# A change to a kernel

A Trainium2 kernel in raw Bass. Each change is traced through the code before it is run; then its result is given, and at the end why.

## The inputs

From the reference program:

~~~python
kernel_name = 'mk_vit_tower_d2_tok_img512_r4_921aa7'
~~~

The reference program's inputs, by name, type and shape:

~~~text
x: float32 [64, 3, 224, 224]
L0_tok_W: float32 [128, 2352]
L0_tok_b: float32 [128]
L0_tok_class_token: float32 [1, 128]
L0_tok_pos_embed: float32 [65, 128]
L0_attn_W_in: float32 [256, 128]
L0_attn_b_in: float32 [256]
L0_attn_W_out: float32 [128, 128]
L0_attn_b_out: float32 [128]
L0_attn_A: float32 [128]
L0_attn_B: float32 [128]
L0_attn_gamma: float32 [128]
L0_attn_beta: float32 [128]
L0_ffn_router_w: float32 [8, 128]
L0_ffn_router_b: float32 [8]
L0_ffn_fc1_w: float32 [8, 512, 128]
L0_ffn_fc1_b: float32 [8, 512]
L0_ffn_fc2_w: float32 [8, 128, 256]
L0_ffn_fc2_b: float32 [8, 128]
L1_attn_W_Q: float32 [128, 128]
L1_attn_b_Q: float32 [128]
L1_attn_W_K: float32 [128, 128]
L1_attn_b_K: float32 [128]
L1_attn_W_V: float32 [128, 128]
L1_attn_b_V: float32 [128]
L1_attn_W_O: float32 [128, 128]
L1_attn_b_O: float32 [128]
L1_ffn_ln1_g: float32 [128]
L1_ffn_ln1_b: float32 [128]
L1_ffn_Wq: float32 [128, 128]
L1_ffn_bq: float32 [128]
L1_ffn_Wk: float32 [128, 128]
L1_ffn_bk: float32 [128]
L1_ffn_Wv: float32 [128, 128]
L1_ffn_bv: float32 [128]
L1_ffn_Wo: float32 [128, 128]
L1_ffn_bo: float32 [128]
L1_ffn_gate_W: float32 [128, 8]
L1_ffn_gate_b: float32 [8]
L1_ffn_W1: float32 [8, 128, 512]
L1_ffn_b1: float32 [8, 512]
L1_ffn_W2: float32 [8, 512, 128]
L1_ffn_b2: float32 [8, 128]
~~~

## The kernel

This version passes the check below. Parts that the changes do not touch are left out, as marked.

~~~python
from contextlib import ExitStack
import concourse.bass as bass
from concourse import mybir
F32 = mybir.dt.float32
I32 = mybir.dt.int32
BF16 = mybir.dt.bfloat16
ALU = mybir.AluOpType
ACT = mybir.ActivationFunctionType
AX = mybir.AxisListType
D = 128
B = 64
S = 65
NP = S - 1
GI = 8
G = B // GI
GT = GI * S
TP = 104
T = GT // TP
NT = G * T
# ... lines 20 to 24 left out
E = 8
TOP = (2, 1)
ET = 128
NE = tuple(-(-((k * B * S + E * (ET - 1)) // ET) // 8) * 8 for k in TOP)
# ... lines 29 to 31 left out
HALF = GI // 2 * S
CAP = B * S + ET
CHOOSE = (12, 6)
SETTLE = 5
EPS = 1e-5
# ... lines 37 to 51 left out
def build_program(nc, d):
    ctx = ExitStack()
    with ctx:
# ... lines 55 to 58 left out
        ps = ctx.enter_context(nc.psum_tensor("ps", [128, 8, 512], F32))
# ... lines 60 to 77 left out
        slot = sb("slot", [TP, 2, NT], I32)
# ... lines 79 to 82 left out
        chose = sb("chose", [TP, 2, NT, E])
        place = sb("place", [TP, 2, NT])
        largest_is, ranked_id, without, pos = (sb(n, [TP, T, E]) for n in ("largest_is", "ranked_id", "without", "pos"))
        lowest = sb("lowest", [TP, T])
        chosen = sb("chosen", [TP, T + 1, E])
        picked = sb("picked", [TP, 2, T, E])
        next_row = sb("next_row", [TP, E])
# ... lines 90 to 110 left out
        keysM, at = carve(at, D, (2, GI, H, S))
        qT, at = carve(at, D, (2, GT))
        vals, at = carve(at, S, (2, GI, H, HA))
# ... lines 114 to 145 left out
        tokT = sb("tokT", [D, GI, S])
# ... lines 147 to 154 left out
        state = sb("state", [D, GI, S])
# ... lines 156 to 167 left out
        def tok_psum(bank, n=T):
            return ps[0:TP, bank:bank + 2, :].rearrange("p a n -> p (a n)")[:, 0:n * D]\
                .rearrange("p (t d) -> p t d", d=D)
        def tok_tile(bank, t):
            return ps[0:TP, bank + t // 4, t % 4 * D:(t % 4 + 1) * D]
        def feat_tile(bank, t):
            k = t // 3
            return ps[:, bank + k, (t - 3 * k) * TP:(t - 3 * k + 1) * TP]
# ... lines 176 to 211 left out
        def stand(eng, sem_, value):
            eng.wait_ge(sem_, value)
            eng.sem_inc(s_stood, 1)
# ... lines 215 to 219 left out
        def norm_means(dve, q, count):
            stats, mv = q["tiles"][0:2]
            stand(dve, q["stats_ready"], count)
# ... lines 223 to 228 left out
        def norm_spread(pool, q, count, eps=None):
            _, mv, spread, rstd = q["tiles"]
            stand(pool, q["mean_ready"], count)
            if eps is None:
                ins = pool.tensor_scalar(spread[:, :], mv[:, :, 1], EPS, None, ALU.add)
            else:
                ins = pool.tensor_tensor(spread[:, :], mv[:, :, 1], eps[:, :], ALU.add)
            ins.then_inc(q["spread_ready"], 1)
            pool.wait_ge(q["spread_ready"], count)
            pool.tensor_tensor(rstd[:, :], spread[:, :], halves[:, :], ALU.pow).then_inc(q["rstd_ready"], 1)
        def norm_apply(dve, q, dst, src, count, r=None):
# ... lines 240 to 244 left out
            for t in range(T):
                last = dve.tensor_scalar(dst[:, t, :], src[:, t, :], mv[:, t, 0:1], rstd[:, t:t + 1],
                                         ALU.subtract, ALU.mult)
            return last
        rs = [{n: sem(f"route{k}_{n}") for n in ("step", "chose", "ranked", "settled")} for k in range(2)]
        s_gap = sem("logit_gaps_ready")
        s_exp = sem("exponentials_ready")
        s_tiles = sem("expert_tiles_ready")
        def steps(eng, emit, first, inner, last):
            for i in range(first[0], first[1]):
                emit(i, i % 2)
            a = first[1]
            with eng.Fori(0, inner // 2) as k:
                for j in range(2):
                    emit(2 * k + (a + j), (a + j) % 2)
            for i in range(a + inner, last):
# ... lines 261 to 267 stand in the diff
                if g >= 2:
                    sp.wait_ge(p1["patch_mm"], g - 1)
                for k, (a, b) in enumerate(PARTS):
                    sp.dma_start(xs[:, par, a:b, :], d["xa"][g, :, a:b, :]).then_inc(x_in[par][k], 16)
                sp.dma_start(xs[0:KR, par, KF, :], d["xr"][g]).then_inc(x_in[par][2], 16)
            emit(0)
            emit(1)
            with sp.Fori(0, 3) as k:
                for par in range(2):
                    g = 2 * k + (2 + par)
                    sp.wait_ge(p1["patch_mm"], g - 1)
# ... lines 279 to 283 left out
        def out_tiles(a, b):
            bank, first = (7, 0) if a < 4 else (6, 4)
            return ps[0:TP, bank, (a - first) * D:(b - first) * D].rearrange("p (t d) -> p t d", d=D)
        def p1_tensor(pe):
# ... lines 288 to 301 left out
            def project(g):
                pe.wait_ge(q["normT_ready"], g + 1)
                pe.wait_ge(q["h_saved"], g + 1)
                for m, bank in ((M_Z, 2), (M_G, 4)):
                    for k, (o, n) in enumerate(SPLIT):
                        last = pe.matmul(ps[:, bank + k, 0:n], mats[:, m, :], xT[:, o:o + n], start=True, stop=True)
                last.then_inc(q["zg_mm"], 1)
            def project_out(g):
                pe.wait_ge(q["state_ready"], GI * g + GI)
# ... lines 311 to 316 left out
            def turn_router(g):
# ... lines 318 to 320 left out
                after(pe, rs[0]["settled"], SETTLE * (g - 1) + 2 if not isinstance(g, int) or g else 0)
# ... lines 322 to 332 left out
            def emit(i, par):
                use = i // 2 + 1 if isinstance(i, int) else None
                full = has(i, 0, G)
                def chunks(a, b):
                    for c in range(a, b):
                        rows_n = 128 if c < KF else KR
                        last = pe.matmul(ps[:, par, :], wp[0:rows_n, c, :], xs[0:rows_n, par, c, :],
                                         start=(c == 0), stop=(c == KF))
                    return last
                def loaded(k):
                    per = 32 if k == 2 else 16
                    if use is not None:
                        pe.wait_ge(x_in[par][k], per * use)
                    else:
                        pe.wait_ge(x_in[par][k], (i - par) * (per // 2) + per)
# ... lines 348 to 359 stand in the diff
                    chunks(5, 6)
                    loaded(1)
                    chunks(6, 10)
                if has(i, 1, G + 1):
                    turn_norm(i - 1)
                if full:
                    chunks(10, 12)
                    loaded(2)
                if has(i, 1, G + 1):
                    project(i - 1)
                if full:
                    chunks(12, 19).then_inc(q["patch_mm"], 1)
# ... lines 372 to 374 left out
                if has(i, 1, G + 1):
                    project_out(i - 1)
                if has(i, 3, G + 3):
                    pe.wait_ge(q["gate_ready"], up_to(i))
                    rank(pe, 0, i - 3, 5)
            steps(pe, emit, P1_FIRST, P1_INNER, P1_LAST)
        def p1_scalar(act):
            q = p1
            def emit(i, par):
                if has(i, 1, G + 1):
                    g = i - 1
                    act.wait_ge(q["tok_turned"], g + 1)
                    act.activation(h_tok[:, bass.ts(g, T), :], tok_psum(2), ACT.Copy).then_inc(q["h_saved"], 1)
                if has(i, 3, G + 3):
# ... lines 389 to 394 left out
                    last = act.activation(xf_all[:, bass.ts(g, T), :], xf[:, :, :], ACT.Copy)
                    last.then_inc(q["xfT_kept"], 1)
                if has(i, 1, G + 1):
# ... lines 398 to 409 left out
            steps(act, emit, P1_FIRST, P1_INNER, P1_LAST)
        def shrink(dve, g):
            q = p1
            n = SHRINK * g
            def then(ins, k):
                ins.then_inc(q["shrink_step"], 1)
                dve.wait_ge(q["shrink_step"], n + k)
            then(dve.tensor_reduce(largest[:, :], y[:, :, :], AX.X, ALU.max, apply_absolute_value=True), 1)
            then(dve.tensor_scalar(largest[:, :], largest[:, :], 1.0, None, ALU.max), 2)
            then(dve.reciprocal(shrunk[:, :], largest[:, :]), 3)
            dve.tensor_tensor(y[:, :, :], y[:, :, :], shrunk[:, :].unsqueeze(2).broadcast_to([TP, T, D]), ALU.mult)
            dve.tensor_scalar(limit[:, :], shrunk[:, :], 2.0 ** 64, 1e12, ALU.mult, ALU.min)
            then(dve.scalar_tensor_tensor(out=eps_shrunk[:, :], in0=shrunk[:, :], scalar=EPS, in1=shrunk[:, :],
                                          op0=ALU.mult, op1=ALU.mult), 4)
            dve.tensor_tensor(limit2[:, :], limit[:, :], limit[:, :], ALU.mult)
            then(dve.tensor_scalar(eps_shrunk2[:, :], eps_shrunk[:, :], 1e-30, None, ALU.max), 5)
        def judge(dve, g):
            q = p1
            mv, rstd = norm_tiles[1][1], norm_tiles[1][3]
            n = SHRINK * g
            dve.wait_ge(n_out["rstd_ready"], 2 * g + 1)
            dve.scalar_tensor_tensor(out=in_range[:, :], in0=mv[:, :, 1], scalar=float(D), in1=limit2[:, :],
                                     op0=ALU.mult, op1=ALU.is_lt).then_inc(q["shrink_step"], 1)
# ... lines 433 to 439 stand in the diff
                dve.wait_ge(q["patch_mm"], g + 1)
                after(dve, q["tok_turned"], g)
                dve.scalar_tensor_tensor(out=tokT[:, :, 1:S],
                                         in0=ps[:, par, :].rearrange("p (a s) -> p a s", s=NP),
                                         scalar=cols[:, C_TOKB:C_TOKB + 1],
                                         in1=posT[:, 1:S].unsqueeze(1).broadcast_to([D, GI, NP]),
                                         op0=ALU.add, op1=ALU.mult).then_inc(q["patch_read"], 1)
            def emit(i, par):
                has1, has2, has3 = has(i, 1, G + 1), has(i, 2, G + 2), has(i, 3, G + 3)
                if has1:
# ... lines 450 to 455 stand in the diff
                    dve.wait_ge(q["xb_ready"], g + 1)
                    for a, b in ((0, 4), (4, 5)):
                        last = dve.tensor_tensor(y[:, a:b, :], out_tiles(a, b), xb[:, a:b, :], ALU.add)
                    last.then_inc(q["out_read"], 1)
                    dve.wait_ge(q["out_read"], g + 1)
                    shrink(dve, g)
                    norm_stats(dve, n_out, y, 2 * g + 1)
                if has1:
                    g = i - 1
                    after(dve, q["norm_turned"], g)
                    after(dve, q["xb_ready"], g)
                    norm_apply(dve, n_in, xn[:, 0], h_tok[:, bass.ts(g, T), :], g + 1).then_inc(q["norm_ready"], 1)
                if has3:
                    g = i - 3
                    dve.wait_ge(q["logit_mm"], g + 1)
                    dve.tensor_tensor(logits[:, bass.ts(g, T), :],
                                      ps[0:TP, 6, 256:256 + T * E].rearrange("p (t e) -> p t e", e=E),
                                      route_b[:, 0:1, :].broadcast_to([TP, T, E]), ALU.add)\
                       .then_inc(q["logit_ready"], 1)
                if has2:
# ... lines 476 to 481 left out
                    dve.tensor_tensor(y[:, :, :], xf[:, :, :],
                                      rows[:, R_GAMMA:R_GAMMA + 1, :].broadcast_to([TP, T, D]), ALU.mult)\
# ... lines 484 to 486 left out
                    ht = h_tok[:, bass.ts(g, T), :]
                    dve.tensor_tensor(ht, y[:, :, :], hb[:, :, :], ALU.add).then_inc(q["h_ready"], 1)
                    stand(dve, q["h_ready"], g + 1)
                    norm_stats(dve, n_out, ht, 2 * g + 2)
                if has3:
                    stand(dve, q["logit_ready"], i - 2)
                if has1:
                    g = i - 1
                    dve.wait_ge(q["zg_mm"], g + 1)
                    for k, (o, n) in enumerate(SPLIT):
                        dve.tensor_scalar(bz[:, o:o + n], ps[:, 2 + k, 0:n], cols[:, C_BZ:C_BZ + 1],
                                          cols[:, C_B:C_B + 1], ALU.add, ALU.mult)
                    dve.wait_ge(q["gate_ready"], g + 1)
                    dve.tensor_scalar(ga[:, :], gate[:, :], cols[:, C_A:C_A + 1], None, ALU.mult)\
# ... lines 501 to 503 left out
                    for b in range(GI):
                        if b == READ_AT and has(i, 0, G):
                            read_patches(i, par)
                        prev = state[:, (b - 1) % GI, :]
                        if b:
                            dve.wait_ge(q["state_ready"], GI * g + b)
                        dve.tensor_tensor(carried[:, :], ga[:, b * S:(b + 1) * S], prev, ALU.mult)\
                           .then_inc(q["carry_ready"], 1)
                        if has3 and 2 * b < CHOOSE[0]:
                            choose(dve, 0, i - 3, 2 * b)
                        dve.wait_ge(q["carry_ready"], GI * g + b + 1)
                        dve.tensor_tensor(state[:, b, :], carried[:, :], bz[:, b * S:(b + 1) * S], ALU.add)\
                           .then_inc(q["state_ready"], 1)
                        if has3 and 2 * b < CHOOSE[0]:
                            choose(dve, 0, i - 3, 2 * b + 1)
                elif has(i, 0, G):
                    read_patches(i, par)
                elif has3:
                    for k in range(CHOOSE[0]):
                        choose(dve, 0, i - 3, k)
# ... lines 524 to 531 stand in the diff
            dve.tensor_copy(next_row[:, :], regions[:, :])
            dve.tensor_copy(maskb[:, :], maskf[:, :])
            dve.tensor_tensor(tokT[:, 0, 0:1], cols[:, C_CLS:C_CLS + 1], posT[:, 0:1], ALU.mult).then_inc(s_const, 1)
            dve.wait_ge(s_const, 1)
            dve.tensor_copy(tokT[:, 1:GI, 0:1], tokT[:, 0:1, 0:1].broadcast_to([D, GI - 1, 1])).then_inc(s_const, 1)
            dve.wait_ge(s_const, 2)
            steps(dve, emit, P1_FIRST, P1_INNER, P1_LAST)
        def p1_gpsimd(pool):
            q = p1
            def emit(i, par):
                if has(i, 1, G + 1):
                    norm_spread(pool, n_in, i)
                if has(i, 4, G + 4):
                    pool.wait_ge(q["xfT_kept"], i - 3)
                    scatter(pool, 0, i - 4, 0)
                if has(i, 2, G + 2):
                    norm_spread(pool, n_out, 2 * (i - 2) + 1, eps_shrunk2)
                if has(i, 1, G + 1):
# ... lines 550 to 552 left out
                    pool.tensor_tensor(xb[:, :, :], xn[:, 0], rows[:, R_BOUT:R_BOUT + 1, :].broadcast_to([TP, T, D]),
                                       ALU.add).then_inc(q["xb_ready"], 1)
                if has(i, 2, G + 2):
                    norm_spread(pool, n_out, 2 * (i - 2) + 2)
                if has(i, 1, G + 1):
                    g = i - 1
                    after(pool, q["h_ready"], g)
                    pool.tensor_tensor(hb[:, :, :], h_tok[:, bass.ts(g, T), :],
                                       rows[:, R_BETA:R_BETA + 1, :].broadcast_to([TP, T, D]),
                                       ALU.add).then_inc(q["hb_ready"], 1)
                if has(i, 4, G + 4):
# ... lines 564 to 566 left out
        def wide(v, n):
            return v.unsqueeze(2).broadcast_to([TP, n, E])
        def choose(dve, layer, g, k):
            q = rs[layer]
            ts = bass.ts(g, T)
            lg = logits[:, ts, :]
            if k:
                (stand if layer == 1 and k == 5 else after)(dve, q["chose"], CHOOSE[layer] * g + k)
            n, of = (0, lg) if k < 5 else (1, without[:, :, :])
            step = k if k < 5 else k - 6
            if k == CHOOSE[layer] - 1:
                both = chose[:, 0, ts, :], chose[:, 1, ts, :]
                if layer == 0:
                    ins = dve.tensor_tensor(chosen[:, 0:T, :], *both, ALU.add)
                else:
                    ins = dve.tensor_copy(chosen[:, 0:T, :], both[0])
            elif k == 5:
                ins = dve.scalar_tensor_tensor(out=without[:, :, :], in0=chose[:, 0, ts, :], scalar=-3e38, in1=lg,
                                               op0=ALU.mult, op1=ALU.add)
            elif step == 0:
                ins = dve.tensor_reduce(top[:, n, ts], of, AX.X, ALU.max)
            elif step == 1:
                ins = dve.tensor_tensor(largest_is[:, :, :], of, wide(top[:, n, ts], T), ALU.is_equal)
            elif step == 2:
                ins = dve.scalar_tensor_tensor(out=ranked_id[:, :, :], in0=largest_is[:, :, :], scalar=-64.0,
                                               in1=ids[:, :].unsqueeze(1).broadcast_to([TP, T, E]),
                                               op0=ALU.mult, op1=ALU.add)
            elif step == 3:
                ins = dve.tensor_reduce(lowest[:, :], ranked_id[:, :, :], AX.X, ALU.min)
            else:
                ins = dve.tensor_tensor(chose[:, n, ts, :], ranked_id[:, :, :], wide(lowest[:, :], T), ALU.is_equal)
            ins.then_inc(q["chose"], 1)
        def rank(pe, layer, g, bank):
            q = rs[layer]
            pe.wait_ge(q["chose"], CHOOSE[layer] * (g + 1))
            pe.matmul(ps[0:TP, bank, 0:(T + 1) * E], later[:, :], chosen[:, :, :].rearrange("p t e -> p (t e)"),
                      start=True, stop=False)
            for t in range(T):
# ... lines 605 to 627 stand in the diff
                pool.indirect_dma_start(out=d["slots"],
                                        out_offset=bass.IndirectOffsetOnAxis(ap=slot[:, k, t:t + 1], axis=0),
                                        in_=xf_all[:, t, :], in_offset=None).then_inc(s_scattered, 16)
        def route_vector(dve, layer):
            q = rs[layer]
            K, N = TOP[layer], NE[layer]
            count = [0]
            def then(ins):
                count[0] += 1
                ins.then_inc(q["step"], 1)
                dve.wait_ge(q["step"], count[0])
            dve.wait_ge(q["settled"], SETTLE * G)
# ... lines 640 to 643 left out
            dve.tensor_copy(tail_row[:, :], next_row[0:1, :])
            then(dve.tensor_tensor(re[4], next_row[:, :], regions[:, :], ALU.subtract))
            then(dve.tensor_scalar(counted_i[:, 0, :], re[4], float(ET - 1), None, ALU.add))
            then(dve.tensor_single_scalar(counted_i[:, 1, :], counted_i[:, 0, :], ET.bit_length() - 1,
                                          ALU.arith_shift_right))
            then(dve.tensor_copy(re[0], counted_i[:, 1, :]))
            then(dve.tensor_tensor_scan(re[1], ones[:, 0:E], re[0], 0.0, ALU.mult, ALU.add))
            ends = re[1][0:1, 0:E - 1].unsqueeze(1).broadcast_to([1, N, E - 1])
            then(dve.tensor_tensor(past[:, 0:N, 0:E - 1], ends,
                                   tile_no[:, 0:N].unsqueeze(2).broadcast_to([1, N, E - 1]), ALU.is_le))
            dve.tensor_tensor(past2[:, 0:N, 0:E - 1], past[:, 0:N, 0:E - 1],
                              re[0][0:1, 0:E - 1].unsqueeze(1).broadcast_to([1, N, E - 1]), ALU.mult)
            then(dve.tensor_reduce(past_n[:, 0, 0:N], past[:, 0:N, 0:E - 1], AX.X, ALU.add))
            dve.tensor_copy(tile_expert[:, 0:N], past_n[:, 0, 0:N])
            then(dve.tensor_reduce(past_n[:, 1, 0:N], past2[:, 0:N, 0:E - 1], AX.X, ALU.add))
            then(dve.tensor_tensor(past_n[:, 2, 0:N], tile_no[:, 0:N], past_n[:, 1, 0:N], ALU.subtract))
            then(dve.tensor_scalar(past_n[:, 3, 0:N], past_n[:, 2, 0:N], float(ET), None, ALU.mult))
            then(dve.scalar_tensor_tensor(out=past_n[:, 1, 0:N], in0=past_n[:, 0, 0:N], scalar=float(CAP),
                                          in1=past_n[:, 3, 0:N], op0=ALU.mult, op1=ALU.add))
            dve.tensor_tensor(tile_row[:, 0:N], past_n[:, 1, 0:N],
                              next_row[0:1, E - 1:E].broadcast_to([1, N]), ALU.min).then_inc(s_tiles, 1)
            then(dve.tensor_tensor(re[2], re[1], re[0], ALU.subtract))
            then(dve.scalar_tensor_tensor(out=re[3], in0=re[2], scalar=float(ET), in1=regions[:, :],
                                          op0=ALU.mult, op1=ALU.subtract))
            for k in range(K):
                then(dve.tensor_tensor(rt[0], chose[:, k, :, :], re[3].unsqueeze(1).broadcast_to([TP, NT, E]), ALU.mult))
                then(dve.tensor_reduce(rv[k], rt[0], AX.X, ALU.add))
                then(dve.tensor_tensor(result_slot[:, k, :], place[:, k, :], rv[k], ALU.add))
            dve.wait_ge(s_exp, layer + 1)
            if layer == 0:
                then(dve.tensor_scalar(rv[6], rv[5], 1.0, None, ALU.add))
                then(dve.reciprocal(weight[:, 0, :], rv[6]))
                then(dve.tensor_tensor(weight[:, 1, :], rv[5], weight[:, 0, :], ALU.mult))
            else:
                then(dve.tensor_reduce(rv[6], rt[4], AX.X, ALU.add))
                then(dve.reciprocal(weight[:, 0, :], rv[6]))
# ... lines 680 to 686 left out
        def route_sync(sp, layer):
            sp.wait_ge(s_tiles, layer + 1)
            sp.wait_ge(s_zero, 1)
            for e in range(E):
                row = sp.value_load(tail_row[0:1, e:e + 1], min_val=e * CAP, max_val=e * CAP + B * S)
                sp.dma_start(d["slots"][bass.ds(row, ET), :], zeros[:, :]).then_inc(s_tails, 16)
# ... lines 693 to 699 left out
        def tiles(eng, emit, layer, start):
            N = NE[layer]
# ... lines 702 to 714 left out
        def expert_of(eng, t):
            return eng.value_load(tile_expert[0:1, bass.ds(t, 1)], min_val=0, max_val=E - 1)
        def experts_sync(sp, layer):
            q = ex
            base = NE[0] * layer
            N = NE[layer]
            up = d[f"up{layer}"]
            results = d[f"results{layer}"]
            def fetch(t, r):
                e = expert_of(sp, t)
                after(sp, q["hid_ready"], t + (base - RING + 1))
                sp.dma_start(up_w[:, r, :], up[bass.ds(e, 1)].squeeze(0)).then_inc(tile_in[r], 16)
            def store(t, r):
                sp.wait_ge(q["out_ready"], t + (base + PACK))
                sp.dma_start(results[bass.ds(t * ET, PACK * ET), :].rearrange("(n p) d -> p n d", p=ET),
# ... lines 730 to 745 left out
        def experts_gpsimd(pool, layer):
            base = NE[0] * layer
            def fetch(t, r):
                row = pool.value_load(tile_row[0:1, bass.ds(t, 1)], min_val=0, max_val=E * CAP - ET)
                after(pool, ex["rows_turned"], t + (base - RING + 1))
                pool.dma_start(rows_in[:, r, :], d["slots"][bass.ds(row, ET), :]).then_inc(rows_at[r], 16)
# ... lines 752 to 756 left out
        def experts_tensor(pe, layer):
# ... lines 758 to 764 left out
            def up(t, r):
# ... lines 766 to 768 left out
                for f in range(4):
                    bank, at = (2 * (f // 2), f % 2) if layer == 0 else (0, f)
                    last = pe.matmul(ps[:, bank + r % 2, at * ET:(at + 1) * ET], up_w[:, r, f * D:(f + 1) * D],
                                     rowsT[:, r % 2, :], start=True, stop=True)
                last.then_inc(q["up_mm"], 1)
            def down(t, r, e):
                pe.wait_ge(q["hid_ready"], t + (base + 1))
                after(pe, q["out_ready"], t + (base - 1))
                for c in range(U):
                    last = pe.matmul(ps[:, 4 + r % 2, 0:D], hid[:, r % 2, c, :],
                                     down_w[:, bass.ds(e, 1), c, :].squeeze(1), start=(c == 0), stop=(c == U - 1))
# ... lines 780 to 812 left out
        def experts_vector(dve, layer):
            q = ex
            base = NE[0] * layer
            def emit(t, r):
# ... lines 817 to 820 left out
                if layer == 0 and within(t + 1, layer):
                    n, r1 = t + 1, (r + 1) % RING
                    dve.wait_ge(q["silu_ready"], n + 1)
                    for c in range(2):
                        last = dve.scalar_tensor_tensor(
                            out=hid[:, r1 % 2, c, :], in0=ps[:, 2 + r1 % 2, c * ET:(c + 1) * ET],
                            scalar=up_w[:, r1, 4 * D + 2 + c:4 * D + 3 + c],
                            in1=silu_h[:, r1 % 2, c * ET:(c + 1) * ET], op0=ALU.add, op1=ALU.mult)
                    last.then_inc(q["hid_ready"], 1)
                if within(t, layer):
# ... lines 831 to 833 left out
                    dve.tensor_tensor(rows_out[:, r, :], ps[:, 4 + r % 2, 0:D],
                                      bias2[:, bass.ds(expert_of(dve, t), 1), :].squeeze(1), ALU.add).then_inc(q["out_ready"], 1)
# ... lines 836 to 839 left out
        def gather(pool, layer, dst, index, signal):
            pool.indirect_dma_start(out=dst, out_offset=None, in_=d[f"results{layer}"],
                                    in_offset=bass.IndirectOffsetOnAxis(ap=index, axis=0)).then_inc(signal, 16)
# ... lines 843 to 847 left out
        def last_vector(dve):
            for g in range(G):
                dve.wait_ge(rows_at[g], 16 * (sum(NE) // RING + T))
                for t in range(g * T, (g + 1) * T):
                    last = dve.scalar_tensor_tensor(out=h_tok[:, t, :], in0=got_all[:, t, :],
                                                    scalar=weight[:, 0, t:t + 1], in1=h_tok[:, t, :],
                                                    op0=ALU.mult, op1=ALU.add)
                last.then_inc(s_last, 1)
        def last_sync(sp):
            for g in range(G):
                sp.wait_ge(s_last, g + 1)
                sp.dma_start(d["out"][:, g * T:(g + 1) * T, :], h_tok[:, g * T:(g + 1) * T, :]).then_inc(s_out, 16)
            sp.wait_ge(s_out, 16 * G)
# ... lines 861 to 866 stand in the diff
               ("stats_ready mean_ready spread_ready rstd_ready norm_ready keysM_ready scores_mm peak_ready "
                "diff_ready prob_ready turn_mm probT_ready av_mm rden_ready o_ready o_turned outT_ready "
                "last_turned last_kept combined index_ready pool_ready y_ready y2_ready ones_ready t_ready t_kept").split()}
        at_["full"] = {j: sem(f"full_{j}") for j in JOBS if j != "gr"}
        at_["empty"] = {j: sem(f"empty_{j}") for j in JOBS if j != "gr"}
        at_["tiles"] = norm_tiles[0]
        fin = {n: sem("fin_" + n) for n in ("stats_ready", "mean_ready", "spread_ready", "rstd_ready")}
        fin["tiles"] = norm_tiles[1]
        def job_group(i, j):
            return i + 1 if j[0] in "tkqv" else i - {"g2": 2, "gr": 3}.get(j, 1)
        def job_list(i, layer):
            return [j for j in JOBS if (layer or j[0] != "g") and has(job_group(i, j), 0, G)]
        def job_bank(j):
            return 5 if j[1] == "1" else 7
        def job_before(i, j, layer):
            def same_bank(i):
                return [k for k in job_list(i, layer) if job_bank(k) == job_bank(j)]
# ... lines 884 to 895 left out
        def img(i, m, r):
            n = GI * i + (m + r)
# ... lines 898 to 903 left out
        def attention_tensor(pe, layer):
# ... lines 905 to 907 left out
            def take(i, j):
                before = job_before(i, j, layer)
                if before and before[0] == "gr":
                    pe.wait_ge(rs[1]["settled"], SETTLE * before[1] + 2)
                elif before:
                    pe.wait_ge(q["empty"][before[0]], before[1] + (1 + (L if before[0][0] != "g" else 0)))
            def job(i, j, par):
# ... lines 915 to 917 left out
                if j == "gr":
                    rank(pe, 1, g, job_bank(j))
# ... lines 920 to 923 left out
                if j[0] == "f":
                    if h == 0:
                        pe.wait_ge(q["outT_ready"], GI * (g + (L + 1)))
                    for t in tiles:
                        last = pe.matmul(ps[0:TP, job_bank(j), t % 4 * D:(t % 4 + 1) * D], outT[:, gp, t * TP:(t + 1) * TP],
                                         mats[:, M + 3, :], start=True, stop=True)
                elif j[0] in "tg" and j != "g2":
# ... lines 931 to 933 left out
                    for t in tiles:
                        last = pe.transpose(ps[:, job_bank(j), t % 4 * TP:(t % 4 + 1) * TP], src[:, t, :], ident[0:TP, 0:TP])
                elif j[0] in "kq":
                    if j == "k0":
                        pe.wait_ge(q["empty"]["t1"], g + (L + 1))
                    last = pe.matmul(ps[:, job_bank(j), 0:HALF], mats[:, M + (j[0] == "k"), :], xT[:, half], start=True, stop=True)
                elif j[0] == "v":
                    for a in range(GI // 2):
                        b = h * (GI // 2) + a
                        last = pe.matmul(ps[0:S, job_bank(j), a * D:(a + 1) * D], xT[:, b * S:(b + 1) * S], mats[:, M + 2, :],
                                         start=True, stop=True)
                else:
                    pe.wait_ge(q["empty"]["g1"], g + 1)
                    for t in range(T):
                        last = pe.matmul(ps[0:TP, job_bank(j), t * E:(t + 1) * E], tT[:, t * TP:(t + 1) * TP],
                                         route_w[:, 1, :], start=True, stop=True)
                last.then_inc(q["full"][j], 1)
            def emit(i, par):
                for m in range(GI):
                    ok, n = img(i, m, 1)
                    if ok:
                        p, b = (m + 1) % 2, (m + 1) % GI
                        gp = par if m + 1 < GI else 1 - par
                        g = i if m + 1 < GI else i + 1
                        if b in (0, GI // 2):
                            pe.wait_ge(q["keysM_ready"], 2 * g + (2 * L + (1 if b == 0 else 2)))
                            pe.wait_ge(q["empty"]["q1"], g + (L + 1))
                        after(pe, q["diff_ready"], n + (N0 - 1))
                        for k in range(2):
                            bank = ps[0:S, 2 * p + k, 0:HALF]
                            if layer == 0:
                                pe.matmul(bank, identb[0:S, 0:S], maskb[:, :], start=True, stop=False)
                            last = pe.matmul(bank, qT[:, gp, b * S:(b + 1) * S],
# ... lines 967 to 969 left out
                    ok, n = img(i, m, -1)
                    if ok:
                        p, b = (m - 1) % 2, (m - 1) % GI
# ... lines 973 to 980 left out
                    ok, n = img(i, m, 0)
                    if ok:
# ... lines 983 to 990 left out
                    ok, n = img(i, m, -1)
                    if ok:
# ... lines 993 to 995 left out
                    ok, n = img(i, m, 0)
                    if ok:
# ... lines 998 to 1000 left out
        def attention_scalar(act, layer):
# ... lines 1002 to 1004 left out
            def job(i, j, par):
# ... lines 1006 to 1012 left out
                if j[0] == "t":
                    last = act.activation(xT[:, tok], ps[:, job_bank(j), 0:nt * TP], ACT.Copy)
                elif j[0] == "k":
                    after(act, q["keysM_ready"], 2 * g + 2 * L)
                    last = act.activation(keysT[:, half], ps[:, job_bank(j), 0:HALF], ACT.Identity, bias=cols[:, C + 1:C + 2])
                elif j[0] == "q":
                    last = act.activation(qT[:, gp, half], ps[:, job_bank(j), 0:HALF], ACT.Identity, bias=cols[:, C:C + 1])
                elif j[0] == "v":
                    last = act.activation(vals[:, gp, 4 * h:4 * h + 4, :, 0:DK],
                                          ps[0:S, job_bank(j), :].rearrange("p (a h k) -> p a h k", a=4, h=H), ACT.Copy)
                else:
                    last = act.activation(tT[:, tok], ps[:, job_bank(j), 0:nt * TP], ACT.Copy)
                    if h:
                        act.activation(xf_all[:, bass.ts(g, T), :], xf[:, :, :], ACT.Copy).then_inc(q["t_kept"], 1)
                last.then_inc(q["empty"][j], 1)
            def emit(i, par):
                for m in range(GI):
                    ok, n = img(i, m, 0)
                    if ok:
# ... lines 1032 to 1034 left out
                    ok, n = img(i, m, -1)
                    if ok:
                        gp = par if m else 1 - par
                        b = (m - 1) % GI
# ... lines 1039 to 1043 left out
                    ok, n = img(i, m, 0)
                    if ok:
                        act.wait_ge(q["last_turned"], n + (N0 + 1))
                        act.activation(probT[:, m % 2, H - 1, :], turned(H - 1), ACT.Copy).then_inc(q["last_kept"], 1)
                    ok, n = img(i, m, 1)
                    if ok:
# ... lines 1050 to 1053 left out
                    for j in job_list(i, layer):
                        if job_slot(j) == m and j[0] in "tkqvg" and j not in ("g2", "gr"):
                            job(i, j, par)
            steps(act, emit, AT_FIRST[layer], AT_INNER, AT_LAST[layer])
        def attention_vector(dve, layer):
            q = at_
            L, N0 = G * layer, B * layer
            def combine(g, gp, k):
                dve.wait_ge(got_in[gp], got_count(g, gp))
                after(dve, q["combined"], 2 * g + k)
                for t in range(T):
                    ht = h_tok[:, bass.ds(g * T + t, 1), :].squeeze(1)
                    last = dve.scalar_tensor_tensor(out=ht, in0=got[:, gp, k, t, :],
# ... lines 1067 to 1072 stand in the diff
                for m in range(GI):
                    ok, n = img(i, m, 1)
                    if ok:
                        p = (m + 1) % 2
                        banks = ps[0:S, 2 * p:2 * p + 2, 0:HALF].rearrange("p a (h s) -> p a h s", s=S)
                        dve.wait_ge(q["scores_mm"], n + (N0 + 1))
                        dve.tensor_reduce(peak[:, p, :].rearrange("p (a h) -> p a h", a=2), banks, AX.X, ALU.max)\
                           .then_inc(q["peak_ready"], 1)
                    ok, n = img(i, m, -1)
                    if ok:
# ... lines 1083 to 1088 stand in the diff
                                          rden[:, :].unsqueeze(2).broadcast_to([S, H, DK]), ALU.mult)\
                           .then_inc(q["o_ready"], 1)
                    ok, n = img(i, m, 1)
                    if ok:
                        dve.wait_ge(q["peak_ready"], n + (N0 + 1))
                        after(dve, q["prob_ready"], n + (N0 - 1))
                        dve.tensor_tensor(diff[:, p, :, :].rearrange("p (a h) s -> p a h s", a=2), banks,
                                          peak[:, p, :].rearrange("p (a h) -> p a h", a=2).unsqueeze(3)
                                          .broadcast_to([S, 2, 4, S]), ALU.subtract).then_inc(q["diff_ready"], 1)
                    if m == 0 and nxt:
                        if layer == 0:
                            stand(dve, q["combined"], 2 * i + 4)
                        norm_sums(dve, q, h_tok[:, bass.ts(i + 1, T), :])
                    if m == 1 and nxt:
                        norm_means(dve, q, i + (L + 2))
                    if m == 2 and nxt:
# ... lines 1105 to 1108 left out
                        norm_apply(dve, q, xn[:, gp], h_tok[:, bass.ts(g, T), :], g + (L + 1)).then_inc(q["norm_ready"], 1)
                    if m == 1 and prv:
# ... lines 1111 to 1114 left out
                        for h, (a, b) in enumerate(((0, 4), (4, 5))):
                            dve.wait_ge(q["full"][f"f{h}"], g + (L + 1))
                            dst = h_tok[:, bass.ds(g * T + a, b - a), :] if layer == 0 else y[:, a:b, :]
                            bank = ps[0:TP, job_bank(f"f{h}"), 0:(b - a) * D].rearrange("p (t d) -> p t d", d=D)
                            dve.tensor_tensor(dst, bank, hb[:, a:b, :], ALU.add).then_inc(q["empty"][f"f{h}"], 1)
                    if m == 3 and prv and layer == 1:
                        g = i - 1
                        dve.wait_ge(q["empty"]["f1"], g + (L + 1))
# ... lines 1123 to 1128 left out
                    if nxt:
                        g = i + 1
                        for h, a, b in KEYS.get(m, ()):
                            if a == 0:
                                dve.wait_ge(q["empty"][f"k{h}"], g + (L + 1))
                                after(dve, q["scores_mm"], GI * (g + (L - 1)))
                            for hd in range(a, b):
                                last = dve.tensor_scalar(
                                    keysM[:, gp, 4 * h:4 * h + 4, hd, :],
                                    keysT[:, h * HALF:(h + 1) * HALF].rearrange("p (a s) -> p a s", s=S),
# ... lines 1139 to 1151 stand in the diff
                        g = i - 2
                        dve.wait_ge(q["full"]["g2"], g + 1)
                        dve.tensor_tensor(logits[:, bass.ts(g, T), :],
                                          ps[0:TP, 7, 0:T * E].rearrange("p (t e) -> p t e", e=E),
                                          route_b[:, 1:2, :].broadcast_to([TP, T, E]), ALU.add)\
                           .then_inc(q["empty"]["g2"], 1)
            if layer == 0:
                combine(0, 0, 0)
                combine(0, 0, 1)
            dve.memset(vals[:, :, :, :, DK:HA].rearrange("p a b h k -> p (a b h) k"), 1.0).then_inc(q["ones_ready"], 1)
            dve.wait_ge(q["ones_ready"], layer + 1)
            steps(dve, emit, AT_FIRST[layer], AT_INNER, AT_LAST[layer])
        def attention_gpsimd(pool, layer):
            q = at_
            L, N0 = G * layer, B * layer
            def fetch_results(g, gp):
                after(pool, q["combined"], 2 * g - 2)
                pool.tensor_copy(slot_now[:, gp, :, :], result_slot[:, :, bass.ds(g * T, T)]).then_inc(q["index_ready"], 1)
                stand(pool, q["index_ready"], g + 1)
# ... lines 1171 to 1173 left out
            def emit(i, par):
                if layer == 0 and has(i + 2, 0, G):
                    fetch_results(i + 2, par)
                if has(i - 1, 0, G):
                    g = i - 1
                    gp = 1 - par
                    after(pool, q["empty"]["f1"], g + L)
                    src = h_tok[:, bass.ts(g, T), :] if layer == 0 else xn[:, gp]
                    row = R_BO0 + layer
                    pool.tensor_tensor(hb[:, :, :], src, rows[:, row:row + 1, :].broadcast_to([TP, T, D]),
                                       ALU.add).then_inc(q["pool_ready"], 1)
                if has(i + 1, 0, G):
                    norm_spread(pool, q, i + (L + 2))
                if has(i - 1, 0, G) and layer == 1:
# ... lines 1188 to 1190 left out
                    pool.tensor_tensor(y[:, :, :], xf[:, :, :], rows[:, R_G1:R_G1 + 1, :].broadcast_to([TP, T, D]),
                                       ALU.mult).then_inc(q["y2_ready"], 1)
                    pool.wait_ge(q["y2_ready"], g + 1)
                    pool.tensor_tensor(xf[:, :, :], y[:, :, :], rows[:, R_B1:R_B1 + 1, :].broadcast_to([TP, T, D]),
                                       ALU.add).then_inc(q["t_ready"], 1)
# ... lines 1196 to 1200 left out
            else:
                for i in range(-1, G + 3):
                    emit(i, i % 2)
                    if has(i - 3, 0, G):
# ... lines 1205 to 1267 left out
        def _(dve):
# ... lines 1269 to 1277 left out
            dve.tensor_copy(next_row[:, :], regions[:, :]).then_inc(s_regions, 1)
# ... lines 1279 to 1287 left out
        def _(pool):
# ... lines 1289 to 1302 left out
            pool.wait_ge(s_scattered, 16 * NT * TOP[0])
# ... lines 1304 to 1310 left out
            pool.wait_ge(s_scattered, 16 * NT * sum(TOP))
# ... lines 1312 to 1314 left out
def kernel(**inputs):
# ... lines 1316 to 1320 left out
    x = f["x"].reshape(G, GI, 3, 8, P, 8, P).transpose(0, 2, 4, 6, 1, 3, 5).reshape(G, KF * 128 + KR, GI * NP)
# ... lines 1322 to 1342 left out
    arrays = {
# ... lines 1344 to 1350 left out
        "rows": np.broadcast_to(rows, (TP, NROW, D)),
        "route_w": np.stack([f["L0_ffn_router_w"].T, f["L1_ffn_gate_W"]], 1),
        "route_b": np.broadcast_to(np.stack([f["L0_ffn_router_b"], f["L1_ffn_gate_b"]]), (TP, 2, E)),
        "bias2_0": np.broadcast_to(f["L0_ffn_fc2_b"], (128, E, D)),
        "bias2_1": np.broadcast_to(f["L1_ffn_b2"], (128, E, D)),
        "tile_no": np.arange(max(NE), dtype=np.float32)[None],
        "mask": mask,
        "regions": np.broadcast_to(CAP * np.arange(E, dtype=np.float32), (TP, E)),
        "ids": np.broadcast_to(np.arange(E, dtype=np.float32), (TP, E)),
# ... lines 1360 to 1376 left out
~~~

## The check

Each version is built for the chip and then run in the instruction-level simulator with its race detector on. The run must end, and the outputs must be finite and agree with the reference within bounds. A version can fail by a data race, a semaphore race, a deadlock, NaN or inf, wrong values, a read of memory that it has not written, or a refusal by the build. The simulator fills memory that was never written with NaN and refuses most reads of bytes that still belong to an earlier tile.

## Change 1, to the kernel above

~~~diff
--- before.py
+++ after.py
@@ -261,7 +261,7 @@
                 emit(i, i % 2)
         def has(i, lo, hi):
             return not isinstance(i, int) or lo <= i < hi
-        P1_FIRST, P1_INNER, P1_LAST = (0, 4), 4, G + 3
+        P1_FIRST, P1_INNER, P1_LAST = (0, 4), 4, G + 4
         def p1_sync(sp):
             def emit(g):
                 par = g % 2
@@ -348,12 +348,11 @@
                 if full:
                     after(pe, q["patch_read"], i - 1)
                     loaded(0)
-                    chunks(0, 1)
-                    chunks(1, 2)
+                    chunks(0, 3)
                 if has(i, 3, G + 3):
                     turn_router(i - 3)
                 if full:
-                    chunks(2, 5)
+                    chunks(3, 5)
                 if has(i, 3, G + 3):
                     router(i - 3)
                 if full:
@@ -433,7 +432,7 @@
             dve.wait_ge(q["shrink_step"], n + 6)
             dve.tensor_tensor(kept[:, :], rstd[:, :], in_range[:, :], ALU.mult).then_inc(q["shrink_step"], 1)
             dve.wait_ge(q["shrink_step"], n + SHRINK)
-        READ_AT = 6
+        READ_AT = 3
         def p1_vector(dve):
             q = p1
             def read_patches(g, par):
@@ -450,6 +449,9 @@
                     g = i - 1
                     stand(dve, q["h_saved"], g + 1)
                     norm_stats(dve, n_in, h_tok[:, bass.ts(g, T), :], g + 1)
+                if has(i, 4, G + 4):
+                    for k in range(SETTLE):
+                        settle(dve, 0, i - 4, 5, k)
                 if has2:
                     g = i - 2
                     dve.wait_ge(q["out_mm"], g + 1)
@@ -524,8 +526,6 @@
                 if has2:
                     g = i - 2
                     norm_apply(dve, n_out, xf, h_tok[:, bass.ts(g, T), :], 2 * g + 2).then_inc(q["xf_ready"], 1)
-                if has3:
-                    settle(dve, 0, i - 3, 5)
             dve.wait_ge(s_in, 16 * len(loads))
             dve.memset(state[:, :, :], 0.0)
             dve.memset(chosen[:, T, :], 0.0)
@@ -605,23 +605,25 @@
                 last = pe.matmul(ps[0:TP, bank, (t + 1) * E:(T + 1) * E], ones[:, :],
                                  chosen[:, t:t + 1, :].broadcast_to([TP, T - t, E]), start=False, stop=(t == T - 1))
             last.then_inc(q["ranked"], 1)
-        def settle(dve, layer, g, bank):
+        def settle(dve, layer, g, bank, k):
             q = rs[layer]
-            K, ts, n = TOP[layer], bass.ts(g, T), SETTLE * g
-            def then(ins, k):
-                ins.then_inc(q["settled"], 1)
-                dve.wait_ge(q["settled"], n + k)
-            dve.wait_ge(q["ranked"], g + 1)
-            then(dve.tensor_tensor(pos[:, :, :], ps[0:TP, bank, 0:T * E].rearrange("p (t e) -> p t e", e=E),
-                                   next_row[:, :].unsqueeze(1).broadcast_to([TP, T, E]), ALU.add), 1)
-            dve.tensor_tensor(next_row[:, :], next_row[:, :], ps[0:TP, bank, T * E:(T + 1) * E], ALU.add)\
-               .then_inc(q["settled"], 1)
-            for k in range(K):
-                last = dve.tensor_tensor(picked[:, k, :, :], pos[:, :, :], chose[:, k, ts, :], ALU.mult)
-            then(last, 3)
-            dve.tensor_reduce(place[:, 0:K, ts], picked[:, 0:K, :, :], AX.X, ALU.add).then_inc(q["settled"], 1)
-            stand(dve, q["settled"], n + 4)
-            dve.tensor_copy(slot[:, 0:K, ts], place[:, 0:K, ts]).then_inc(q["settled"], 1)
+            K, ts = TOP[layer], bass.ts(g, T)
+            if k == 0:
+                dve.wait_ge(q["ranked"], g + 1)
+                ins = dve.tensor_tensor(pos[:, :, :], ps[0:TP, bank, 0:T * E].rearrange("p (t e) -> p t e", e=E),
+                                        next_row[:, :].unsqueeze(1).broadcast_to([TP, T, E]), ALU.add)
+            elif k == 1:
+                ins = dve.tensor_tensor(next_row[:, :], next_row[:, :], ps[0:TP, bank, T * E:(T + 1) * E], ALU.add)
+            else:
+                (stand if k == 4 else after)(dve, q["settled"], SETTLE * g + k)
+                if k == 2:
+                    for n in range(K):
+                        ins = dve.tensor_tensor(picked[:, n, :, :], pos[:, :, :], chose[:, n, ts, :], ALU.mult)
+                elif k == 3:
+                    ins = dve.tensor_reduce(place[:, 0:K, ts], picked[:, 0:K, :, :], AX.X, ALU.add)
+                else:
+                    ins = dve.tensor_copy(slot[:, 0:K, ts], place[:, 0:K, ts])
+            ins.then_inc(q["settled"], 1)
         def scatter(pool, layer, g, k):
             pool.wait_ge(rs[layer]["settled"], SETTLE * (g + 1))
             for t in range(g * T, (g + 1) * T):
@@ -861,6 +863,7 @@
         JOBS = ("gr", "f0", "f1", "g2", "t0", "t1", "k0", "k1", "q0", "q1", "v0", "v1", "g0", "g1")
         JOB_SLOT = {"f": 1, "g2": 2, "t": 3, "k": 4, "gr": 0, "q": 5, "v": 6, "g": 7}
         KEYS = {5: ((0, 0, 5),), 6: ((0, 5, H), (1, 0, 2)), 7: ((1, 2, H),)}
+        SETTLE_AT = {1: (0, 1), 2: (2,), 3: (3,), 4: (4,)}
         def job_slot(j):
             return JOB_SLOT[j if j in ("g2", "gr") else j[0]]
         at_ = {n: sem("at_" + n) for n in
@@ -1067,6 +1070,16 @@
                                                     scalar=weight[:, k, bass.ds(g * T + t, 1)], in1=ht,
                                                     op0=ALU.mult, op1=ALU.add)
                 last.then_inc(q["combined"], 1)
+            def route_between(i, m):
+                if m == 3 and has(i - 2, 0, G):
+                    stand(dve, q["empty"]["g2"], i - 1)
+                if m >= 3 and has(i - 2, 0, G):
+                    choose(dve, 1, i - 2, m - 3)
+                if m == 0 and has(i - 3, 0, G):
+                    choose(dve, 1, i - 3, GI - 3)
+                if m in SETTLE_AT and has(i - 3, 0, G):
+                    for k in SETTLE_AT[m]:
+                        settle(dve, 1, i - 3, job_bank("gr"), k)
             def emit(i, par):
                 nxt, prv = has(i + 1, 0, G), has(i - 1, 0, G)
                 gp = 1 - par
@@ -1083,6 +1096,9 @@
                         av = ps[0:S, 6, 0:H * HA].rearrange("p (h a) -> p h a", a=HA)
                         dve.wait_ge(q["av_mm"], n + (N0 + 1))
                         dve.reciprocal(rden[:, :], av[:, :, DK]).then_inc(q["rden_ready"], 1)
+                    if layer == 1:
+                        route_between(i, m)
+                    if ok:
                         dve.wait_ge(q["rden_ready"], n + (N0 + 1))
                         after(dve, q["o_turned"], n + (N0 - 1))
                         dve.tensor_tensor(o_tok[:, (m - 1) % 2, :].rearrange("p (h k) -> p h k", h=H), av[:, :, 0:DK],
@@ -1139,13 +1155,6 @@
                                     cols[:, C_HEAD + hd:C_HEAD + hd + 1], None, ALU.mult)
                             if b == H:
                                 last.then_inc(q["keysM_ready"], 1)
-                    if m == 3 and has(i - 2, 0, G) and layer == 1:
-                        g = i - 2
-                        stand(dve, q["empty"]["g2"], g + 1)
-                        for k in range(CHOOSE[1]):
-                            choose(dve, 1, g, k)
-                    if m == 0 and has(i - 3, 0, G) and layer == 1:
-                        settle(dve, 1, i - 3, job_bank("gr"))
                     if m in (3, 4) and layer == 0 and has(i + 2, 0, G):
                         combine(i + 2, par, m - 3)
                     if m == 2 and has(i - 2, 0, G) and layer == 1:
~~~

### Trace

1. The hunks in order.
- P1_LAST goes from 11 to 12 (G = 8), for every phase 1 `steps` call that uses it.
- PE chunks are regrouped from 0-1, 1-2, 2-5 to 0-3, 3-5, in bank `par`.
- READ_AT goes from 6 to 3: `read_patches`, tokT, patch_mm, patch_read.
- Layer 0 `settle` moves from the end of DVE trip i (group i-3) to the front of trip i+1 (group i-4), bank 5.
- `settle` becomes five numbered steps over pos, next_row, picked, place, slot and `settled`.
- SETTLE_AT and `route_between` are added. Layer 1 choose steps 0-4 run at m = 3..7, step 5 at m = 0 of the next trip, and settle at m = 1..4, bank 7.
- The old layer 1 blocks are removed.

2. Trip ranges. `steps` gives 0..3, a loop over 4..7, then 8..11. A symbolic i makes `has(i, 4, G + 4)` true, and the loop starts at 4, so groups 0..3 are settled there. Tail trips 8..11 settle groups 4..7. At i = 11 the printed guards of PE, ACT and the rest of DVE are all false. The pool's own trip range is left out. The pool already reached its `has(i, 4, G + 4)` scatter somehow, and a trip at 12 would be empty. The printed lines do not show a fault there.

3. Chunks: 0-3, 3-5, 5-6, 6-10, 10-12, 12-19 still cover 0..18 once, with start at c = 0 and stop at KF. `loaded(0)` already preceded chunks up to 4. Nothing changes in the data.

4. READ_AT = 3. At b = 3 DVE waits patch_mm i+1. Can PE reach it? PE trip i needs patch_read i-1, then `turn_router`, `turn_norm(i-1)` (norm_ready, issued earlier), and `project` (h_saved, normT_ready). `project_out`, which needs all eight states, comes after patch_mm. No cycle. tokT overwriting is held by `after(dve, q["tok_turned"], g)`. The bz reads of banks 2 and 3 are issued before the b loop, and the state_ready waits at b = 1..3 stand ahead of patch_read. At trip 0 the `elif` path runs; at trip 8 `has(i, 0, G)` is false, so no read occurs.

5. Layer 0 settle moved: is bank 5 overwritten before it is read? `rank(pe, 0, i-3, 5)` closes PE trip i. In trip i+1, `turn_router(i-2)` waits settled >= 5(i-3)+2, which is steps 0 and 1 of group i-3, and it precedes `project`, which writes banks 2..5. For i = 4: rank(0) was in trip 3, turn_router(1) waits for 2, and DVE trip 4 supplies it. The last rank is trip 10, read by DVE in trip 11. The bank is protected.

6. Does that wait now deadlock? DVE trip 4 first stands on h_saved 4, which needs tok_turned 4. In the printed part of PE's `emit`, token turning for group 3 does not occur ahead of `turn_router`, and `turn_norm(3)` already needs its result. The lines 372-374 after patch_mm are left out, so its exact place is unseen, but it appears to belong to trip 3. DVE then needs ranked 1, from the end of PE trip 3, which needs chose 12 and state_ready from DVE trip 3. Both are in the past.

7. Is `chosen` overwritten while rank reads it? choose step 11 of group i-3 in trip i comes after settle(i-4) step 0, which waits ranked i-3. Rank(i-4) has finished, and the same holds on trips 9 and 10.

8. Scatter: the pool in trip i waits settled 5(i-3). DVE reaches it after n_in statistics and before n_out statistics. The pool has served `norm_spread(pool, n_in, i)` first, and its n_out call follows scatter. DVE's settle needs nothing from pool trip i beyond that. The order is sound.

9. The new settle's own waits. Steps 0 and 1 have no wait between them: step 0 reads next_row, step 1 writes it. Is that a race? The old `then(..., 1)` wait has gone. It is a write after a read on VectorE. In the Trainium skill's VectorE page the queue is strict FIFO and the next op does not start until the pipe empties; the stale case it warns of is read after write. Both ops walk matching partitions, and the write begins after the read's stream. Step 2 waits 5g+2, step 3 waits 5g+3, step 4 stands on 5g+4, so every RAW is covered. The next group's step 0 reads next_row after those waits. The pair in step 2 increments once, on the later op, as before. Five increments per group match SETTLE, so route_vector's 40 is met.

10. Layer 1 choose. Logits of group i-2 are written at the end of m = 2 with empty["g2"]; `stand` at m = 3 waits i-1, the right count. Steps 0..4 take m = 3..7; GI-3 = 5 runs at m = 0 with i-3, the same group. Waits are 6g+k. Step 5 copies to chosen; rank(g-1) was already awaited by settle(g-1) at m = 1 of the previous trip. First use is i = 2 choose and i = 3 step 5; last is i = 10 with group 7.

11. Layer 1 settle and bank 7. PE runs `gr` at slot 0, needing chose 6(g+1), issued by DVE at m = 0. DVE settle 0,1 at m = 1 waits ranked g+1. PE's f0 job at slot 1 takes bank 7 after settled 5g+2. DVE waits full f0 only later within m = 1, after `route_between`. A cycle would need PE's gr to wait on DVE m = 1; its `take` waits on the previous trip's jobs only. At i = 9 the job after gr is g2, at slot 2, with the same wait.

12. `ok`, `n` and `av` around `route_between`: the second `if ok` reuses unchanged names; the helper assigns none of them. p is still that of image m+1.

13. Layer 1 scatter waits 5(i-2), met at DVE m = 4 of trip i. The pool has finished emit(i) before it reaches that wait, and DVE m <= 4 asks for nothing from pool emit(i+1).

14. Operands are the same instructions as before, so legality is unchanged, and no buffer is added.

15. Weighing. No failing count or cycle was found. The riskiest new access is the unwaited next_row write of step 1 after step 0's read, closed by VectorE's in-order start; next is bank 5, held by `after(pe, rs[0]["settled"], ...)`. The left-out pool range is the remaining doubt. The forecast is that the version will pass.

Verdict before the run: it passes the check (chance of passing: 84 in 100).

### Result

The version failed with a data race.

~~~text
RaceCondition: Single-core race (core 0)
WRITE(next_row) without proper synchronization with prior op READ(next_row) which is DVE instruction #224, but this WRITE is only synchronized with DVE instructions through #218.
Prior Instruction I-9518 : DVE TensorTensor wait:S[route0_ranked]>=R[DVE_tmp_9515] out=[dt.float32@pos_set:[[40, 104], [1, 40]]] in=[dt.float32@ps_set+2560:[[4096, 104], [1, 40]], dt.float32@next_row_set:[[8, 104], [0, 5], [1, 8]]] op=AluOpType.add  update:S[route0_settled]++1
Current Instruction I-9519 : DVE TensorTensor out=[dt.float32@next_row_set:[[8, 104], [1, 8]]] in=[dt.float32@next_row_set:[[8, 104], [1, 8]], dt.float32@ps_set+2600:[[4096, 104], [1, 8]]] op=AluOpType.add  update:S[route0_settled]++1
~~~

## Trying a fix

The message puts two DVE instructions side by side. I-9518, DVE #224, is `settle` step 0: it reads `next_row` and adds 1 to `route0_settled`. I-9519 is step 1: it writes `next_row` with no wait, and is synchronized only through #218. The old `then(..., 1)` waited for `settled` at n + 1 between them; the rewrite keeps waits only in the branch for k >= 2. Trace step 9 saw the pair but took queue order for completion order. A repair can make step 1 wait for SETTLE * g + 1, the count after step 0. Inside the k == 1 branch it serves both layers, as `SETTLE_AT[1]` issues steps 0 and 1 together too. Steps 2 to 4, and `choose` for k above 0, already wait.

~~~diff
--- before.py
+++ after.py
@@ -614,4 +614,5 @@
                                         next_row[:, :].unsqueeze(1).broadcast_to([TP, T, E]), ALU.add)
             elif k == 1:
+                dve.wait_ge(q["settled"], SETTLE * g + 1)
                 ins = dve.tensor_tensor(next_row[:, :], next_row[:, :], ps[0:TP, bank, T * E:(T + 1) * E], ALU.add)
             else:
~~~

Step 0 of group g raises `settled` to 5g + 1, so the wait orders its read of `next_row` before step 1's write. The count comes from DVE's own preceding instruction, so no cycle can form, and five increments per group remain. The wait matches the one that the passing version had. The remaining risk is a fault that this race hid, in the moved patch read or the layer 1 interleaving; the printed waits there appear complete. Chance of passing: 87 in 100.

The patched version passed the check.

The pass confirms that the wait orders the pair for the checker in both layers' shared `settle`; the patched version was not run on a chip. It cures the fault with the old order, giving up only steps 0 and 1 without a wait between them. "keeps waits only in the branch for k >= 2" is false: `k == 0` waits for `ranked`; it holds for `settled` alone. That steps 2 and 3 of `settle`, and most steps of `choose`, "already wait" rests on `after`, whose body is left out; the pass agrees with it. The printed code shows no other place to mend.

## Why change 1 failed

The rule comes from the message: a VectorE write after a VectorE read of the same bytes needs a semaphore wait or an explicit drain, and queue order does not count. Before the change, `dve.wait_ge(q["settled"], n + k)` inside `then` protected these lines.

Harm on a chip is unclear. The Trainium skill's VectorE page says that the next op waits for an empty pipe, but that one not held starts earlier; its measured stale cases are reads after writes.

The trace in hindsight. Step 9 asked "Is that a race?" of the right pair, noted that "The old `then(..., 1)` wait has gone", and closed it with "the next op does not start until the pipe empties". It dropped the same page's warning that an op that is not held starts earlier, and it took the checker to accept queue order. The words "strict FIFO", which it credits to that page, stand on the TensorE and PSUM pages, and they give queue order, not completion.

In the new code, the `settled` counts 5g+2 to 5g+4 are waited for inside `settle` and 5g+1 is not, which shows the gap before any run.

Step 15 ranked this as the riskiest access but rested on "VectorE's in-order start", which closes nothing here. The trip ranges of step 2, the 40 increments of step 9 and the bank 5 wait of step 5 recount correctly. Step 4 errs in a detail that did not decide the result: at b = 3 `read_patches` is issued before that trip's `state_ready` wait, so only the waits at b = 1 and 2 stand ahead of `patch_read`. Step 1 gives the moved `settle` the group i-4 in trip i+1; counted that way the group is i-3, since the `i - 4` of the code counts from the new trip's own i. The failing run stopped in layer 0; the patched version ran through both layers, with the one added line in the shared `settle`.

To carry over. When a chain of same-engine VectorE steps is split into numbered steps, list the semaphore value each old step waited for and find that value, or another wait that covers the same accesses, in the new code. A VectorE write after a VectorE read of the same bytes still needs a completion wait that covers the read, or an explicit drain, to pass this checker.
